# A change to a kernel

A Trainium2 kernel in raw Bass. Each change is traced through the code before it is run; then its result is given, and at the end why.

## The inputs

The reference program's inputs, by name, type and shape:

~~~text
x: float32 [1, 256, 256]
ctx_1024: float32 [1, 4096, 256]
mask_Bx1xS2_bk0: bool [1, 1, 4096]
mask_Bx1xSxS2_bf1: bool [1, 1, 256, 4096]
L0_xattn_W_out: float32 [256, 256]
L0_xattn_scale: float32 []
L0_xattn_log_C: float32 []
L0_attn_w_qkv: float32 [768, 256]
L0_attn_b_qkv: float32 [768]
L0_attn_qn_w: float32 [16]
L0_attn_kn_w: float32 [16]
L0_attn_w_proj: float32 [256, 256]
L0_attn_b_proj: float32 [256]
L0_ffn_weight: float32 [256, 256]
L1_xattn_Wq: float32 [256, 256]
L1_xattn_bq: float32 [256]
L1_xattn_Wk: float32 [256, 256]
L1_xattn_bk: float32 [256]
L1_xattn_Wv: float32 [256, 256]
L1_xattn_bv: float32 [256]
L1_xattn_Wo: float32 [256, 256]
L1_xattn_bo: float32 [256]
L1_attn_Wq: float32 [16, 64, 256]
L1_attn_bq: float32 [16, 64]
L1_attn_Wk: float32 [16, 64, 256]
L1_attn_bk: float32 [16, 64]
L1_attn_Wv: float32 [16, 64, 256]
L1_attn_bv: float32 [16, 64]
L1_attn_proj: float32 [1024, 256]
L1_ffn_g1: float32 [256]
L1_ffn_g2: float32 [256]
L1_ffn_Wq: float32 [256, 256]
L1_ffn_Wkc: float32 [64, 256]
L1_ffn_Wvc: float32 [64, 256]
L1_ffn_Wo: float32 [256, 256]
L1_ffn_Wr: float32 [8, 256]
L1_ffn_expert_bias: float32 [8]
L1_ffn_sW1: float32 [256, 256]
L1_ffn_sW2: float32 [256, 256]
L1_ffn_sW3: float32 [256, 256]
L1_ffn_eW1: float32 [8, 256, 256]
L1_ffn_eW2: float32 [8, 256, 256]
L1_ffn_eW3: float32 [8, 256, 256]
~~~

## The kernel

This version passes the check below. Parts that the changes do not touch are left out, as marked.

~~~python
from contextlib import ExitStack
import numpy as np
import concourse.bass as bass
from concourse import mybir
F32 = mybir.dt.float32
BF16 = mybir.dt.bfloat16
I32 = mybir.dt.int32
U8 = mybir.dt.uint8
ALU = mybir.AluOpType
ACT = mybir.ActivationFunctionType
AX = mybir.AxisListType
P = 128
S = 256
D = 256
S2 = 4096
H = 16
DH = D // H
QT = S // P
KT = D // P
NCH = S2 // P
UNIT_CH = NCH // 2
UNIT_KEYS = UNIT_CH * P
GROUP_CH = 4
GROUPS = UNIT_CH // GROUP_CH
PARTS = 3
MAXROW = 96
LOROW = MAXROW + PARTS
STACK = LOROW + DH
STACK0 = MAXROW + DH
KSPLIT = 1024
# ... lines 31 to 33 left out
E_DH = 64
# ... lines 35 to 47 left out
    def sb(self, name, shape, dt=F32):
        t = self.ctx.enter_context(self.nc.sbuf_tensor("sb_" + name, shape, dt))
        return t
    def sem(self, name):
        if name not in self.sems:
            self.sems[name] = self.ctx.enter_context(self.nc.semaphore(name))
        return self.sems[name]
class Order:
    def __init__(self, eng, sem, count):
        self.eng, self.sem, self.count = eng, sem, count
# ... lines 58 to 62 left out
def allocate(k):
    nc = k.nc
    k.kd0 = nc.dram_tensor("k_parts_l0", [8, P // DH, PARTS, DH, KSPLIT], BF16, kind="Internal").ap()
    k.kd1 = nc.dram_tensor("k_parts_l1", [H, PARTS * DH, S2], BF16, kind="Internal").ap()
    k.qd = nc.dram_tensor("q_parts", [2, PARTS, D, S], BF16, kind="Internal").ap()
    k.ps = k.ctx.enter_context(nc.psum_tensor("ps", [P, 8, 512], F32))
    k.x = k.sb("x", [P, QT, D])
    k.ident = k.sb("ident", [P, P])
    k.ident_bf = k.sb("ident_bf", [P, P], BF16)
    k.quad_sum = k.sb("quad_sum", [P, 32])
# ... lines 73 to 83 left out
    k.o_nat = k.sb("o_nat", [P, QT, D])
# ... lines 85 to 87 left out
    k.q_p = k.sb("q_p", [P, PARTS, KT, S], BF16)
    k.q_all = k.sb("q_all", [P, H, S], BF16)
    k.q_st = k.sb("q_st", [P, 2, S], BF16)
    k.k_st = k.sb("k_st", [P, 4, UNIT_KEYS], BF16)
# ... lines 92 to 94 left out
    k.probs = k.sb("probs", [P, 2, UNIT_KEYS // P, S])
    k.acc_sb = k.sb("acc_sb", [P, 2, S])
    k.rec = k.sb("rec", [P, 2, QT])
# ... lines 98 to 107 left out
    k.w1_o = k.sb("w1_o", [P, KT, D])
    k.b1_qo = k.sb("b1_qo", [P, 2, D])
    k.any_keep = k.sb("any_keep", [P, QT])
# ... lines 111 to 117 stand in the diff
    k.q_m = k.sb("q_m", [P, 2, S], BF16)
# ... lines 119 to 124 stand in the diff
    at = [0]
    def carve(n):
        at[0] += n
        return k.early[:, at[0] - n:at[0]]
# ... lines 129 to 156 left out
    k.inv = k.sb("inv", [P, 2 * H])
# ... lines 158 to 163 left out
    k.a_q = k.sb("a_q", [P, QT, D], BF16)
    k.a_qT = k.sb("a_qT", [P, KT, S], BF16)
    flat = lambda t, dims: t.rearrange(f"p {dims} -> p ({dims})")
# ... lines 167 to 172 stand in the diff
    k.kT_self = pf[:, 6144:6656].rearrange("p (t n) -> p t n", t=KT)
    k.v_self = pf[:, 6656:7680].rearrange("p (t h n) -> p t h n", t=KT, h=H)
    qa = flat(k.q_all[:, :, :], "h q").bitcast(F32)
# ... lines 176 to 178 left out
    k.e_kT = k.k_st[:, :, :].rearrange("p s n -> p (s n)").bitcast(F32)[:, 0:E_T * S].rearrange("p (t q) -> p t q", q=S)
# ... lines 180 to 243 left out
def store_q_parts(k, sp, layer):
    split, stored = k.sem("q_split"), k.sem("q_stored")
    sp.wait_ge(split, 1)
    for p in range(PARTS):
        sp.dma_start(k.qd[layer, p].rearrange("(t r) q -> r t q", t=KT), k.q_p[:, p]).then_inc(stored, 16)
Q_LOADS = 2 * PARTS + 1
def load_q_stack(k, sp, layer):
    stored, loaded = k.sem("q_stored"), k.sem("q_loaded")
    sp.wait_ge(stored, 16 * PARTS)
    rows = [(r * DH, r // 2) for r in range(2 * PARTS)] + [(LOROW, 0)]
    for row, p in rows:
        sp.dma_start(k.q_all[row:row + DH, :, :],
                     k.qd[layer, p].rearrange("(h d) q -> d h q", d=DH)).then_inc(loaded, 16)
    assert len(rows) == Q_LOADS
def load_k_unit(k, sp, kd, h, half, slot, loaded):
    ks = slice(half * UNIT_KEYS, (half + 1) * UNIT_KEYS)
    for r in range(PARTS):
        sp.dma_start(k.k_st[2 * DH * r:2 * DH * (r + 1), slot, :], kd[h, 0:2 * DH, ks]).then_inc(loaded, 16)
    sp.dma_start(k.k_st[LOROW:STACK, slot, :], kd[h, 2 * DH:3 * DH, ks]).then_inc(loaded, 16)
K_LOADS = PARTS + 1
def load_early_weights(k, sp):
# ... lines 265 to 267 left out
    sp.dma_start(k.b_qkv0[:, :], i["L0_attn_b_qkv"].unsqueeze(0).to_broadcast([P, 3 * D])).then_inc(w2, 16)
    sp.dma_start(k.b_proj0[:, :], i["L0_attn_b_proj"].unsqueeze(0).to_broadcast([P, D])).then_inc(w2, 16)
    sp.dma_start(k.w_qkn[:, 0, :], i["L0_attn_qn_w"].unsqueeze(0).to_broadcast([P, DH])).then_inc(w2, 16)
    sp.dma_start(k.w_qkn[:, 1, :], i["L0_attn_kn_w"].unsqueeze(0).to_broadcast([P, DH])).then_inc(w2, 16)
# ... lines 272 to 274 left out
    sp.dma_start(k.b1_qo[:, 0, :], i["L1_xattn_bq"].unsqueeze(0).to_broadcast([P, D])).then_inc(w2, 16)
    sp.dma_start(k.b1_qo[:, 1, :], i["L1_xattn_bo"].unsqueeze(0).to_broadcast([P, D])).then_inc(w2, 16)
    sp.dma_start(k.w_proj0[:, :, :], i["L0_attn_w_projT"].rearrange("(t p) n -> p t n", p=P)).then_inc(w2, 16)
W2_LOADS = 12
def load_ctx_pair(k, eng, n, loaded):
    eng.dma_start(k.v_pairs[:, n], k.i["ctx_by_pair"][:, n]).then_inc(loaded, 16)
# ... lines 281 to 283 left out
def load_block(k, eng, n, blk):
    eng.dma_start(blk[:, n % 3], k.i["ctxT_blocks"][n]).then_inc(k.sem(f"ctxT_in{n % 3}"), 16)
# ... lines 286 to 298 left out
def load_k0_unit(k, sp, unit, slot, loaded):
    rows = unit.rearrange("b s d n -> (s d) b n")
    dst = k.k_st[:, slot, :].rearrange("p (b n) -> p b n", n=KSPLIT)
    for r in range(PARTS):
        sp.dma_start(dst[2 * DH * r:2 * DH * (r + 1)], rows[0:2 * DH]).then_inc(loaded, 16)
    sp.dma_start(dst[MAXROW:STACK0], rows[2 * DH:3 * DH]).then_inc(loaded, 16)
# ... lines 305 to 316 left out
def stage_cross0(k):
    nc, i = k.nc, k.i
    probs = k.probs[:, :, :, :]
# ... lines 320 to 323 left out
    k_in = [k.sem(f"a_k_in{j}") for j in range(4)]
# ... lines 325 to 328 left out
    blk = late[:, PARTS * KSPLIT:2 * PARTS * KSPLIT].rearrange("p (b n) -> p b n", n=KSPLIT)
    def scores_bank(g):
        return k.ps[:, 2 * (g % 2):2 * (g % 2) + 2, :].rearrange("p b (c q) -> p (b c) q", q=S)
    def turned(n):
        return k.ps[0:STACK0, 6 + n % 2, :].bitcast(BF16)
# ... lines 334 to 343 left out
    with nc.Block() as block:
        @block.sync
        def _(sp):
# ... lines 347 to 364 left out
            def body(it, more):
                for j in range(4):
                    if more:
                        sp.wait_ge(s["scores"], it * 16 + 4 * (j + 1))
# ... lines 369 to 522 left out
        def _(pe):
            t = nc.tensor
            def turn(n):
                if n == 0:
                    pe.wait_ge(s["q_rows"], 2)
                if n >= 2:
                    pe.wait_ge(s["q_stack"], n - 1)
                for h in range(4):
                    if 4 * n + h < 2:
                        continue
                    for q in range(QT):
                        last = t.transpose(turned(n)[:, (h * QT + q) * P:(h * QT + q + 1) * P],
                                           k.q_rows[:, q * (H - 2) + 4 * n + h - 2, :], k.ident_bf[:, :])
                last.then_inc(s["q_turned"], 1)
            def qk(it, j, g, first):
                u = 4 * it + j
                if first and j == 0:
                    if g == 0:
                        pe.wait_ge(s["q_first"], 1)
                    if g % 2 == 0:
                        pe.wait_ge(first_in[g // 2], 16 * FIRST_LOADS)
                elif g == 0:
                    pe.wait_ge(k_in[j], 16 * K_LOADS * (it if j == 0 else it + 1))
                    if j % 2 == 0 and not first:
                        pe.wait_ge(s["staged"], u - 2)
                if not (first and j == 0 and g < 2):
                    pe.wait_ge(s["tanh"], 4 * u + g - 1)
                out = scores_bank(g)
                for c in range(GROUP_CH):
                    n = GROUP_CH * g + c
                    last = t.matmul(out[:, c, :], k.k_st[0:STACK0, j, n * P:(n + 1) * P], k.q_st[0:STACK0, j // 2, :],
                                    start=True, stop=True)
                last.then_inc(s["scores"], 1)
            def pv(it, j, c, first):
                b = j // 2
                if c == 0:
                    pe.wait_ge(s["exp"], 4 * it + j + 1)
                    if first:
                        if j == 0:
                            pe.wait_ge(s["keep"], 3)
                        pe.wait_ge(s["v_first"], 1 + b)
                    elif j % 2 == 0:
                        pe.wait_ge(s["o_read"], 2 * it + b - 1)
                for m in range(4):
                    ch = 4 * c + m
                    last = t.matmul(k.ps[32 * m:32 * m + 32, 4 + b, 0:S], k.v_st[:, b, (j % 2) * UNIT_CH + ch, :],
                                    probs[:, j % 2, ch, :], start=(j % 2 == 0 and c == 0), stop=(j % 2 == 1 and c == 3))
                if c == 3:
                    last.then_inc(s["pv"], 1)
            def sel(h, b):
                pe.wait_ge(s["acc_copied"], h + 1)
                for q in range(QT):
                    last = t.matmul(k.ps[:, 4 + b, S + 32 * q:S + 32 * (q + 1)], k.acc_sb[:, b, q * P:(q + 1) * P],
                                    k.quad_sum[:, :], start=True, stop=True)
                last.then_inc(s["sel"], 1)
            def project(it, j, first, second=False):
# ... lines 579 to 598 left out
                else:
                    for m in range(2):
                        ch = 2 * (j - 2) + m
# ... lines 602 to 650 left out
        def _(dve):
            v = nc.vector
            def split_k(it, j, first):
                n = 4 * it + j
                base = 6 * it + 3 * j
                src = k.ps[:, 6 + j, :]
# ... lines 657 to 690 left out
            def copy_acc(h, b):
                dve.wait_ge(s["pv"], 2 * h + 2)
                v.tensor_copy(k.acc_sb[:, b, :], k.ps[:, 4 + b, 0:S]).then_inc(s["acc_copied"], 1)
            def normalise(h, b):
                o = k.ps[:, 4 + b, S:S + 32 * QT].rearrange("p (q n) -> p q n", q=QT)
                dve.wait_ge(s["sel"], h + 1)
                v.reciprocal(k.rec[:, b, :], o[:, :, DH]).then_inc(s["rec"], 1)
                dve.wait_ge(s["rec"], h + 1)
                v.tensor_tensor(k.o_nat[:, :, bass.ds(h * DH, DH)], o[:, :, 0:DH],
                                k.rec[:, b, :].unsqueeze(2).to_broadcast([P, QT, DH]), ALU.mult).then_inc(s["o_read"], 1)
# ... lines 701 to 713 left out
            def turned_to_stack(n):
                h0 = 2 if n == 0 else 4 * n
                dve.wait_ge(s["q_turned"], n + 2)
                v.tensor_copy(k.q_all[0:STACK0, h0:4 * n + 4, :].rearrange("p h q -> p (h q)"),
                              turned(n)[:, (h0 - 4 * n) * S:4 * S]).then_inc(s["q_stack"], 1)
# ... lines 719 to 721 left out
            v.tensor_tensor(blk[:, 0], blk[:, 0], parts[:, 0, 0], ALU.subtract).then_inc(s["first_res"], 1)
# ... lines 723 to 727 left out
            v.tensor_tensor(parts[:, 0, 2], blk[:, 0], parts[:, 0, 1], ALU.subtract).then_inc(k.sem("k0_split"), 1)
# ... lines 729 to 772 left out
def keep_busy(k, n, bank, cols=2 * D):
    for _ in range(n):
        k.nc.tensor.matmul(k.ps[:, bank, 0:cols], k.ones_sq[:, :], k.w1_o[:, :, :].rearrange("p t n -> p (t n)")[:, 0:cols], start=True, stop=True)
def update_pe(k, pe, tag, src, n_k, w, turn, norm=True):
    if turn:
        transpose_rows(k, k.o_nat, 0, k.sem(tag + "_oT_ps"))
        keep_busy(k, 1, 3, D)
    pe.wait_ge(k.sem(tag + "_oT"), 1)
    rows_linear(k, src, n_k, w, None, 1, k.sem(tag + "_y"))
# ... lines 782 to 785 left out
def update_dve(k, dve, link, tag, bias, turn, norm=True):
# ... lines 787 to 800 left out
    def __init__(self, k, pairs, causal, q_of, k_of, v_of, out_of, scores, turned, interleave=1, joined=False):
# ... lines 802 to 804 left out
        self.scores, self.turned = scores, turned
# ... lines 806 to 812 left out
def small_pe(k, pe, a, ahead_of_values=None):
    t = k.nc.tensor
    s = {n: k.sem("small_" + n) for n in ("S", "exp", "pn", "PT", "PT_copied", "out")}
    def scores(n):
        heads, q = a.pairs[n]
        nk = a.tiles(q) * P
        if n >= 2:
            pe.wait_ge(s["exp"], 2 * (a.base + n - 1))
# ... lines 821 to 827 left out
    def turn(n):
        q = a.pairs[n][1]
        pe.wait_ge(s["pn"], 2 * (a.base + n + 1))
        if n >= 2:
            pe.wait_ge(s["PT_copied"], a.base + n - 1)
        for e in range(2):
            for c in range(a.tiles(q)):
                last = t.transpose(a.turned(n)[:, (2 * e + c) * P:(2 * e + c + 1) * P],
                                   k.sp_rows[:, n % 2, e, c * P:(c + 1) * P], k.ident[:, :])
        last.then_inc(s["PT"], 1)
# ... lines 838 to 859 left out
def small_act(k, act, a):
    sc = k.nc.scalar
    s = {n: k.sem("small_" + n) for n in ("max", "exp", "PT", "PT_copied", "out")}
    def copy_turned(n):
# ... lines 864 to 868 left out
        sc.activation(k.sp_T[:, n % 2, :].rearrange("p (e m) -> p e m", e=2)[:, :, 0:nk],
                      a.turned(n).rearrange("p (e m) -> p e m", e=2)[:, :, 0:nk], ACT.Copy).then_inc(s["PT_copied"], 1)
    for n, (_, q) in enumerate(a.pairs):
# ... lines 872 to 875 left out
        for e in range(2):
            sc.activation(k.sp_rows[:, n % 2, e, 0:nk], a.scores(n)[:, e, 0:nk], ACT.Exp,
                          bias=k.nmax[:, 2 * n + e:2 * n + e + 1],
                          accum_out=k.sums[:, 2 * n + e:2 * n + e + 1]).then_inc(s["exp"], 1)
# ... lines 880 to 882 left out
def small_dve(k, dve, a, beside=None):
    v = k.nc.vector
    s = {n: k.sem("small_" + n) for n in ("S", "max", "exp", "pn", "inv")}
    def row_max(n):
# ... lines 887 to 889 left out
        v.tensor_reduce(k.nmax[:, 2 * n:2 * n + 2], a.scores(n)[:, :, 0:nk], AX.X, ALU.max, negate=True).then_inc(s["max"], 1)
    row_max(0)
    row_max(1)
    for n, (_, q) in enumerate(a.pairs):
        nk = a.tiles(q) * P
        dve.wait_ge(s["exp"], 2 * (a.base + n + 1))
        v.reciprocal(k.inv[:, 2 * n:2 * n + 2], k.sums[:, 2 * n:2 * n + 2]).then_inc(s["inv"], 1)
        dve.wait_ge(s["inv"], a.base + n + 1)
        for e in range(2):
            v.tensor_scalar(k.sp_rows[:, n % 2, e, 0:nk], k.sp_rows[:, n % 2, e, 0:nk],
                            k.inv[:, 2 * n + e:2 * n + e + 1], None, ALU.mult).then_inc(s["pn"], 1)
# ... lines 901 to 904 left out
def stage_self0(k):
    nc = k.nc
    vec, sc, t = nc.vector, nc.scalar, nc.tensor
    quad = lambda h: slice(32 * (h // 2 % 4), 32 * (h // 2 % 4) + 32)
    half = lambda h: slice(64 * (h // 4 % 2), 64 * (h // 4 % 2) + 64)
    att = Small(k, [((h, h + 4), q) for h0 in (0, 2, 8, 10) for q in range(QT) for h in (h0, h0 + 1)], False,
                q_of=lambda h, q: k.q_four[half(h), h % 4, h // 8, q * P:(q + 1) * P],
                k_of=lambda h, nk: k.kT_self[half(h), h // 8, 0:nk],
                v_of=lambda h, c: k.v_self[:, c, h, :],
                out_of=lambda h, q, r: k.ps[quad(h), 4, h // 8 * S + q * P:h // 8 * S + (q + 1) * P],
                scores=lambda n: k.ps[:, 2 * (n % 2):2 * (n % 2) + 2, 0:S],
                turned=lambda n: k.ps[:, 6 + n % 2, :], joined=True)
    with nc.Block() as block:
        @block.sync
# ... lines 919 to 926 stand in the diff
        @block.gpsimd
        def _(pool):
# ... lines 929 to 931 left out
            for q in range(QT):
                pool.wait_ge(k.sem("b_qk_rows"), q + 1)
                heads = lambda a: a[:, q, :].rearrange("p (s h d) -> p s h d", s=2, d=DH)
                nc.gpsimd.tensor_tensor(heads(k.qk_w), heads(k.qk), k.w_qkn[:, :, :].unsqueeze(2).to_broadcast([P, 2, H, DH]),
# ... lines 936 to 974 left out
        def _(act):
# ... lines 976 to 980 left out
            for q in range(QT):
                act.wait_ge(k.sem("b_qk_rows"), q + 1)
                sc.activation(k.qk_sq[:, q, :], k.qk[:, q, :], ACT.Square).then_inc(k.sem("b_sq"), 1)
            mask_rows(1)
            act.wait_ge(k.sem("b_qkT"), 1)
            for e in range(2):
                sc.activation(k.q_four[:, e].rearrange("p c q -> p (c q)"), k.ps[:, 0, :], ACT.Copy, scale=k.four_mask[:, e:e + 1]).then_inc(k.sem("b_qkT_in"), 1)
            small_act(k, act, att)
        @block.vector
        def _(dve):
# ... lines 991 to 1005 left out
            for q in range(QT):
                dve.wait_ge(k.sem("b_qk"), q + 1)
                vec.tensor_tensor(k.qk[:, q, :], k.ps[:, 3 + q, :], k.b_qkv0[:, 0:2 * D], ALU.add).then_inc(k.sem("b_qk_rows"), 1)
# ... lines 1009 to 1019 left out
            vec.tensor_reduce(k.masked_f[:, :], k.mask_sum[:, :], AX.X, ALU.add).then_inc(k.sem("d_masked_sum"), 1)
            dve.wait_ge(k.sem("b_v"), 1)
            dve.wait_ge(k.sem("b_v_z"), 1)
            for e in range(2):
                of_par = lambda a: a.rearrange("p (j e d) -> p j e d", e=2, d=DH)[:, :, e, :]
                vec.tensor_tensor(k.v_self.rearrange("p t (j e) n -> p t j (e n)", e=2)[:, :, :, 48 * e:48 * e + DH],
                                  k.ps[:, 5, :].rearrange("p (t j e d) -> p t j e d", t=QT, e=2, d=DH)[:, :, :, e, :],
                                  of_par(k.b_qkv0[:, 2 * D:3 * D]).unsqueeze(1).to_broadcast([P, QT, H // 2, DH]), ALU.add).then_inc(k.sem("b_v_in"), 1)
# ... lines 1028 to 1038 left out
def split_rows1(vec, link, src, dst, done):
    n = dst.shape[1]
    pair = lambda m: dst[:, :, 2 * m * DH:2 * (m + 1) * DH].rearrange("p h (r c) -> p h r c", r=2)
    one = lambda m: dst[:, :, 2 * m * DH:2 * m * DH + DH]
    twice = src.unsqueeze(2).to_broadcast([P, n, 2, DH])
    link(vec.tensor_copy(pair(0), twice))
    link(vec.tensor_tensor(src, src, one(0), ALU.subtract))
    link(vec.tensor_copy(pair(1), twice))
    link(vec.tensor_tensor(src, src, one(1), ALU.subtract))
    link(vec.tensor_copy(dst[:, :, LOROW:STACK], one(0)))
# ... lines 1049 to 1078 stand in the diff
        body(0, True, False)
# ... lines 1080 to 1109 stand in the diff
            link = Order(pool, k.sem("pool_order"), k.pool_ordered).link
            link(g.memset(k.v_st[:, :, :, :], 0.0))
# ... lines 1112 to 1118 stand in the diff
            def m_parts(h, b):
                ops = 3 * h
                neg, res, out = k.m_neg[:, b], k.m_res[:, b], k.m_parts[:, b]
# ... lines 1122 to 1128 left out
                g.tensor_tensor(out[:, :, 2], res, out[:, :, 1], ALU.subtract).then_inc(s["m_parts"], 1)
# ... lines 1130 to 1133 left out
            m_parts(0, 0)
            m_parts(1, 1)
            pool.wait_ge(s["q_stack"], H // 4)
            with pool.Fori(1, H // 2) as it:
                stage(2 * it, 0, False)
                m_parts(2 * it, 0)
                stage(2 * it + 1, 1, False)
                m_parts(2 * it + 1, 1)
        @block.scalar
# ... lines 1143 to 1149 stand in the diff
                sc.activation(k.q_all[0:STACK, h0:4 * n + 4, :].rearrange("p h q -> p (h q)"), turned(n)[:, (h0 - 4 * n) * S:4 * S], ACT.Copy
# ... lines 1151 to 1176 stand in the diff
        @block.tensor
        def _(pe):
            t = nc.tensor
# ... lines 1180 to 1186 stand in the diff
                pe.wait_ge(s["copies"], 1)
                for h in range(4):
                    if 4 * n + h < 2:
                        continue
                    for q in range(QT):
                        last = t.transpose(turned(n)[:, (h * QT + q) * P:(h * QT + q + 1) * P],
                                           k.q_rows1[:, FIRST_ROWS + q * (H - 2) + 4 * n + h - 2, :], k.ident_bf[:, :])
                last.then_inc(s["q_turned"], 1)
# ... lines 1195 to 1251 stand in the diff
                        pe.wait_ge(s["acc_copied"], h)
                for m in range(GROUP_CH):
# ... lines 1254 to 1267 stand in the diff
                pe.wait_ge(k.sem("c_aq"), 1)
                o = k.ps[:, 2, :].bitcast(BF16)
                for q in range(QT):
                    for c in range(KT):
                        last = t.transpose(o[:, c * S + q * P:c * S + (q + 1) * P], k.a_q[:, q, c * P:(c + 1) * P], k.ident_bf[:, :])
# ... lines 1273 to 1280 left out
                keep_busy(k, 2, 6)
                pe.wait_ge(s["rows"], 1)
# ... lines 1283 to 1291 stand in the diff
                m_turn(0, 0, True)
                def body(it, first, last):
# ... lines 1294 to 1343 stand in the diff
                all_heads(True)
            with pe.Else():
                all_heads(False)
        @block.vector
        def _(dve):
            v = nc.vector
            link = Order(dve, k.sem("dve_order"), k.dve_ordered).link
# ... lines 1351 to 1367 stand in the diff
            dve.wait_ge(k.sem("c_xn0"), QT)
            link(v.tensor_reduce(k.a_scale[:, :], k.xn[:, :, :], AX.X, ALU.max, apply_absolute_value=True))
            link(v.tensor_scalar(k.a_scale[:, :], k.a_scale[:, :], 1e-8, None, ALU.add))
            link(v.reciprocal(k.a_inv[:, :], k.a_scale[:, :]))
# ... lines 1372 to 1395 left out
            for idx in range(n_m):
                m_read(0, 0, idx)
            m_all(0, 0)
            for idx in range(M_AHEAD):
# ... lines 1400 to 1416 stand in the diff
    for n, name in enumerate(("Wq", "Wk", "Wv")):
        sp.dma_start(k.e_w[:, n], i[f"L1_attn_{name}T"].rearrange("(t p) n -> p t n", p=P)).then_inc(done, 16)
# ... lines 1419 to 1421 left out
    sp.dma_start(k.e_bv, i["L1_attn_bv_row"].to_broadcast([P, 2 * E_T * E_DH])).then_inc(done, 16)
# ... lines 1423 to 1425 left out
    for half in range(2):
# ... lines 1427 to 1432 left out
    sp.dma_start(k.f_be, i["L1_ffn_expert_bias"].unsqueeze(0).to_broadcast([P, N_EXP])).then_inc(done, 16)
def rms_norm(k, dve, link, src, done):
# ... lines 1435 to 1440 left out
    for t in range(QT):
        v.tensor_scalar(k.xn[:, t, :], src[:, t, :], k.rs_y[:, t:t + 1], None, ALU.mult).then_inc(done, 1)
# ... lines 1443 to 1447 left out
def stage_self1(k):
    nc, i = k.nc, k.i
    v, sc, t = nc.vector, nc.scalar, nc.tensor
    by_two = lambda heads: [((h, h + 1), q) for h in range(0, heads, 2) for q in range(QT)]
    half = lambda h: slice(E_DH * (h % 2), E_DH * (h % 2) + E_DH)
    two_banks = lambda n: k.ps[:, 2 * (n % 2):2 * (n % 2) + 2, 0:S]
    turned = lambda n: k.ps[:, 6 + n % 2, :]
    causal = Small(k, by_two(2 * E_T), True,
# ... lines 1456 to 1459 left out
                   scores=two_banks, turned=turned, interleave=2)
    latent = Small(k, by_two(F_H), False,
# ... lines 1462 to 1465 left out
                   scores=two_banks, turned=turned)
# ... lines 1467 to 1478 left out
    with nc.Block() as block:
# ... lines 1480 to 1595 left out
        def _(act):
# ... lines 1597 to 1606 left out
            sc.activation(k.e_kT[:, 0, :], k.ps[:, 5, 0:S], ACT.Copy).then_inc(k.sem("f_qkv"), 1)
            act.wait_ge(k.sem("f_proj"), 3)
            sc.activation(k.f_v, k.ps[:, 6, 0:2 * E_DH].rearrange("p (t n) -> p t n", t=KT), ACT.Copy).then_inc(k.sem("f_qkv"), 1)
            small_act(k, act, latent)
            def gate(n):
# ... lines 1612 to 1614 left out
                sc.activation(k.f_tanh[:, n % 2, :], k.ps[:, n % 2, :], ACT.Tanh, scale=0.5).then_inc(k.sem("g_tanh"), 1)
# ... lines 1616 to 1623 left out
        def _(dve):
# ... lines 1625 to 1638 left out
            def copy_out(bank):
                dve.wait_ge(k.sem("small_out"), causal.base + 4 * (bank + 1))
                v.tensor_copy(k.e_oT.rearrange("p (b g) i c -> p b (g i c)", b=4)[:, bank, :], k.ps[:, 4 + bank % 2, :]).then_inc(k.sem("e_oT"), 1)
# ... lines 1642 to 1778 left out
~~~

## The check

Each version is built for the chip and then run in the instruction-level simulator with its race detector on. The run must end, and the outputs must be finite and agree with the reference within bounds. A version can fail by a data race, a semaphore race, a deadlock, NaN or inf, wrong values, a read of memory that it has not written, or a refusal by the build. The simulator fills memory that was never written with NaN and refuses most reads of bytes that still belong to an earlier tile. The race detector takes semaphore waits and drains, with what follows from them, as order. Queue order serves between TensorE's matmuls and transposes, except in the row-tile case below; on another engine it does not order a compute instruction's write after an earlier compute instruction's read, whatever the distance. It also counts as data races, when nothing orders them, two engines on one PSUM bank and 32-partition quadrant, reads included; two matmuls from different row tiles of one tiling mode into one bank and quadrant; and two Pool instructions in which different Q7 cores both read or both write the same 16 partitions, the cores being counted from each operand's start partition. A wait on an engine's compute instruction covers its earlier compute instructions. Most reads of SBUF or PSUM bytes last written under another tensor's name are refused, padding included.

## Change 1, to the kernel above

~~~diff
--- before.py
+++ after.py
@@ -111,7 +111,7 @@
     k.mask_sum = k.sb("mask_sum", [P, QT])
     k.masked_f = k.sb("masked_f", [P, 1])
     k.masked_i = k.sb("masked_i", [1, 1], I32)
-    k.m_blk = k.sb("m_blk", [P, 2, QT, S2 // 512])
+    k.m_blk = k.sb("m_blk", [P, 2, QT, S2 // 1024])
     k.m_neg = k.sb("m_neg", [P, 2, QT])
     k.m_res = k.sb("m_res", [P, 2, QT])
     k.m_parts = k.sb("m_parts", [P, 2, QT, PARTS], BF16)
@@ -119,6 +119,7 @@
     vf = k.v_rows[:, :, :].rearrange("p c d -> p (c d)")
     k.mask_bias = vf[:, 0:4096].bitcast(BF16).rearrange("p (t n) -> p t n", t=QT)
     k.q_rows1 = vf[:, 4096:6144].bitcast(BF16)[:, 0:QT * H * STACK].rearrange("p (h c) -> p h c", c=STACK)
+    k.k_m = vf[:, 4096:6144].bitcast(BF16).rearrange("p (b n) -> p b n", b=2)
     k.mask_u8 = vf[:, 4096:6144].bitcast(U8).rearrange("p (t n) -> p t n", t=QT)
     k.early = k.sb("early", [P, 8192])
     k.bias_rows = k.sb("bias_rows", [P, 4 * D])
@@ -167,6 +168,7 @@
     pf = flat(k.probs[:, :, :, :], "b c q")
     k.qk_w = pf[:, 0:1024].rearrange("p (t n) -> p t n", t=QT)
     k.q_four = pf[:, 1024:3072].rearrange("p (e c q) -> p e c q", e=4, c=KT)
+    k.o_raw = flat(k.q_p[:, :, :, :], "s t q").bitcast(F32)[:, 0:QT * H * (DH + 1)].rearrange("p (t h c) -> p t h c", t=QT, h=H)
     k.ones_bf = k.q_p.rearrange("p s t q -> p (s t q)")[MAXROW:LOROW, 0:1024]
     k.qk = pf[:, 4096:5120].rearrange("p (t n) -> p t n", t=QT)
     k.qk_sq = pf[:, 5120:6144].rearrange("p (t n) -> p t n", t=QT)
@@ -919,8 +921,8 @@
         def _(sp):
             sp.dma_start(k.mask_u8, k.i["mask_Bx1xSxS2_bf1"].rearrange("a b (t p) n -> p (a b t) n", p=P)).then_inc(k.sem("d_mask_in"), 16)
             for h in range(2):
-                for quarter in range(4):
-                    load_k1_quarter(k, sp, h, h, quarter, k.sem(f"d_k_in{h}{quarter}"))
+                for piece in range(3):
+                    load_k1_piece(k, sp, h, h, piece, k.sem(f"d_k_in{h}{piece}"))
             sp.dma_start(k.k_st[MAXROW:LOROW, :, :].rearrange("p s (a b) -> p (s a) b", b=1024),
                          k.ones_bf.unsqueeze(1).to_broadcast([PARTS, 8, 1024])).then_inc(k.sem("w2_in"), 16)
             sp.wait_ge(k.sem("w2_in"), 16 * (W2_LOADS + 1))
@@ -1049,30 +1051,34 @@
     vec.tensor_copy(pair(2), twice).then_inc(done, 1)
 K_LOADS1 = PARTS + 1
 QUARTER = S2 // 4
-def load_k1_quarter(k, sp, h, b, quarter, loaded):
-    src = k.kd1[h, :, quarter * QUARTER:(quarter + 1) * QUARTER]
-    dst = k.k_st[:, 2 * b + quarter // 2, quarter % 2 * QUARTER:(quarter % 2 + 1) * QUARTER]
+PIECES1 = ((0, QUARTER), (QUARTER, QUARTER), (UNIT_KEYS, UNIT_KEYS))
+def load_k1_piece(k, sp, h, b, piece, loaded):
+    key0, n = PIECES1[piece]
+    src = k.kd1[h, :, key0:key0 + n]
+    dst = k.k_st[:, 2 * b + key0 // UNIT_KEYS, key0 % UNIT_KEYS:key0 % UNIT_KEYS + n]
     for r in range(PARTS):
         sp.dma_start(dst[2 * DH * r:2 * DH * (r + 1), :], src[0:2 * DH, :]).then_inc(loaded, 16)
     sp.dma_start(dst[LOROW:STACK, :], src[2 * DH:3 * DH, :]).then_inc(loaded, 16)
 def stage_cross1(k):
     nc = k.nc
     groups = 2 * GROUPS
-    m_blocks = S2 // 512
-    n_m = QT * m_blocks
-    M_AHEAD = 4
-    ACC_BANK, M_BANK, M_BANKS = 4, 5, 3
-    SEL_TURN = n_m - M_AHEAD
+    units = 2 * groups
+    n_m = QT * S2 // 1024
+    M_AHEAD = 2
+    ACC_BANK, M_BANK, FIRST_BANK = 3, 4, 4
+    SCORE_BANKS = (0, 1, 2) * 5 + (0,)
+    TURN_BANK = 1
+    HALF_ROWS = 64
     FIRST_ROWS = 2 * QT
     q_rest = k.xn.rearrange("p t d -> p (t d)")[:, 0:QT * (H - 2) * DH].rearrange("p (h d) -> p h d", d=DH)
     probs = k.probs[:, :, :, :].rearrange("p b (g c) q -> p (b g) c q", c=GROUP_CH)
     s = {n: k.sem("d_" + n) for n in (
         "scores", "exp", "pv", "q_staged", "v_staged", "m_scores", "m_read", "m_neg", "m_ops", "m_parts",
         "m_turned", "m_rows", "acc_copied", "sel", "rec", "o_read", "rows", "copies", "q_turned", "q_first", "q_stack")}
-    k_in = [[k.sem(f"d_k_in{b}{n}") for n in range(4)] for b in range(2)]
+    k_in = [[k.sem(f"d_k_in{b}{n}") for n in range(3)] for b in range(2)]
     qm_in = [k.sem(f"d_qm_in{b}") for b in range(2)]
-    def scores_bank(g):
-        return k.ps[:, 2 * (g % 2):2 * (g % 2) + 2, :].rearrange("p b (c q) -> p (b c) q", q=S)
+    def scores_bank(u):
+        return k.ps[:, SCORE_BANKS[u], :].rearrange("p (c q) -> p c q", q=S)
     def turned(n):
         return k.ps[0:STACK, n, :].bitcast(BF16)
     def pairs_of_heads(eng, body):
@@ -1080,30 +1086,34 @@
         with eng.Fori(1, H // 2 - 1) as it:
             body(it, False, False)
         body(H // 2 - 1, False, True)
-    def m_bank(turn):
-        return M_BANK + turn % M_BANKS
-    def m_turn_of(idx):
-        return idx - M_AHEAD if idx >= M_AHEAD else SEL_TURN + 1 + idx
-    def m_beside(it, b, n0, n1, last):
-        if n1 <= n_m - M_AHEAD:
-            exists, head, idx0 = not (last and b == 1), ((it, 1) if b == 0 else (it + 1, 0)), M_AHEAD
+    sums_of_parts = k.ps[:, ACC_BANK, S:S + 32 * QT].rearrange("p (q n) -> p q n", q=QT)
+    def m_banks(idx):
+        return slice(M_BANK + 2 * (idx % 2), M_BANK + 2 * (idx % 2) + 2)
+    def m_beside(it, b, n, last):
+        if n < n_m - M_AHEAD:
+            exists, head, idx = not (last and b == 1), ((it, 1) if b == 0 else (it + 1, 0)), M_AHEAD + n
         else:
-            exists, head, idx0 = not last, (it + 1, b), M_AHEAD - n_m
-        return [(head[0], head[1], idx0 + n) for n in range(n0, n1)] if exists else []
+            exists, head, idx = not last, (it + 1, b), M_AHEAD + n - n_m
+        return (head[0], head[1], idx) if exists else None
     with nc.Block() as block:
         @block.sync
         def _(sp):
             def load_q(h, b):
-                sp.dma_start(k.q_m[0:MAXROW, b, :], k.q_all[0:MAXROW, h, :]).then_inc(qm_in[b], 16)
+                for row in (0, HALF_ROWS):
+                    sp.dma_start(k.q_m[row:row + HALF_ROWS, b, :], k.q_all[0:HALF_ROWS, h, :]).then_inc(qm_in[b], 16)
+            def load_k_m(h, b):
+                for row in (HALF_ROWS, HALF_ROWS + 2 * DH):
+                    sp.dma_start(k.k_m[row:row + 2 * DH, b, :], k.kd1[h, 0:2 * DH, UNIT_KEYS:S2]).then_inc(qm_in[b], 16)
             load_late_weights(k, sp)
             sp.wait_ge(s["q_stack"], H // 4)
             with sp.Fori(1, H // 2) as it:
                 for b in range(2):
                     sp.wait_ge(s["m_read"], n_m * 2 * it + n_m * (b - 1))
                     load_q(2 * it + b, b)
-                    for quarter in range(4):
-                        sp.wait_ge(s["scores"], 16 * it - 16 + 8 * b + 2 * (quarter + 1))
-                        load_k1_quarter(k, sp, 2 * it + b, b, quarter, k_in[b][quarter])
+                    load_k_m(2 * it + b, b)
+                    for piece in range(3):
+                        sp.wait_ge(s["scores"], 2 * units * it - 2 * units + units * b + (4, 8, 16)[piece])
+                        load_k1_piece(k, sp, 2 * it + b, b, piece, k_in[b][piece])
         @block.gpsimd
         def _(pool):
             g = nc.gpsimd
@@ -1112,7 +1122,7 @@
             link(g.memset(k.v_st[:, :, :, DH], 1.0))
             def stage(h, b, fresh):
                 if not fresh:
-                    pool.wait_ge(s["scores"], groups * h - groups)
+                    pool.wait_ge(s["scores"], units * h - units)
                     g.tensor_copy(k.q_st[0:STACK, b, :], k.q_all[0:STACK, h, :]).then_inc(s["q_staged"], 1)
                     pool.wait_ge(s["pv"], groups * h - groups)
                 g.tensor_copy(k.v_st[:, b, :, 0:DH], k.v_proj[:, :, bass.ds(h * DH, DH)]).then_inc(s["v_staged"], 1)
@@ -1143,7 +1153,7 @@
         def _(act):
             sc = nc.scalar
             act.wait_ge(s["q_turned"], 1)
-            sc.activation(k.q_st[0:STACK, :, :].rearrange("p b q -> p (b q)"), turned(ACC_BANK)[:, 0:2 * S], ACT.Copy).then_inc(s["q_first"], 1)
+            sc.activation(k.q_st[0:STACK, :, :].rearrange("p b q -> p (b q)"), turned(FIRST_BANK)[:, 0:2 * S], ACT.Copy).then_inc(s["q_first"], 1)
             for n in range(H // 4):
                 h0 = 2 if n == 0 else 4 * n
                 act.wait_ge(s["q_turned"], n + 2)
@@ -1151,26 +1161,31 @@
                               ).then_inc(s["q_stack"], 1)
             def body(it, first, last):
                 for b in range(2):
-                    for g in range(groups):
-                        n = 16 * it + 8 * b + g
-                        act.wait_ge(s["scores"], n + 1)
-                        if not (first and b == 0):
-                            act.wait_ge(s["pv"], n - groups + 1)
-                        sc.activation(probs[:, g], scores_bank(g), ACT.Exp).then_inc(s["exp"], 1)
-                        if g == 0 and not (first and b == 0):
-                            copy_acc(2 * it + b - 1, 1 - b)
+                    h = 2 * it + b
+                    if not (first and b == 0):
+                        copy_acc(h - 1, 1 - b)
+                    for u in range(units):
+                        act.wait_ge(s["scores"], units * h + u + 1)
+                        if u % 2 == 0 and not (first and b == 0):
+                            act.wait_ge(s["pv"], groups * h - groups + u // 2 + 1)
+                        sc.activation(probs[:, u // 2, 2 * (u % 2):2 * (u % 2) + 2, :], scores_bank(u), ACT.Exp).then_inc(s["exp"], 1)
+                        if u == 6 and not (first and b == 0):
+                            copy_out(h - 1)
                     if not (last and b == 1):
-                        m_rows(2 * it + b + 1, 1 - b, first and b == 0)
+                        m_rows(h + 1, 1 - b, first and b == 0)
             def m_rows(h, b, fresh=False):
                 act.wait_ge(s["m_turned"], h + 1)
                 if fresh:
                     act.wait_ge(s["q_first"], 1)
                 else:
                     act.wait_ge(s["q_staged"], h - 1)
-                sc.activation(k.q_st[MAXROW:LOROW, b, :], k.ps[MAXROW:LOROW, 0, 0:S], ACT.Copy).then_inc(s["m_rows"], 1)
+                sc.activation(k.q_st[MAXROW:LOROW, b, :], k.ps[MAXROW:LOROW, TURN_BANK, 0:S], ACT.Copy).then_inc(s["m_rows"], 1)
             def copy_acc(h, b):
                 act.wait_ge(s["pv"], groups * h + groups)
                 sc.activation(k.acc_sb[:, b, :], k.ps[:, ACC_BANK, 0:S], ACT.Copy).then_inc(s["acc_copied"], 1)
+            def copy_out(h):
+                act.wait_ge(s["sel"], h + 1)
+                sc.activation(k.o_raw[:, :, bass.ds(h, 1), :], sums_of_parts[:, :, 0:DH + 1].unsqueeze(2), ACT.Copy).then_inc(s["o_read"], 1)
             m_rows(0, 0, True)
             pairs_of_heads(act, body)
             copy_acc(H - 1, 1)
@@ -1180,7 +1195,7 @@
             def turn_first():
                 for h in range(2):
                     for q in range(QT):
-                        last = t.transpose(turned(ACC_BANK)[:, (h * QT + q) * P:(h * QT + q + 1) * P],
+                        last = t.transpose(turned(FIRST_BANK)[:, (h * QT + q) * P:(h * QT + q + 1) * P],
                                            k.q_rows1[:, q * 2 + h, :], k.ident_bf[:, :])
                 last.then_inc(s["q_turned"], 1)
             def turn(n):
@@ -1195,57 +1210,60 @@
             def m_scores(it, b, idx, masked, first, begin=False):
                 h = 2 * it + b
                 blk, q = divmod(idx, QT)
-                quarter = idx // 4
+                fresh = first and h < 2
                 if idx == 0 and begin:
                     pe.wait_ge(s["q_first"], 1)
+                    pe.wait_ge(k_in[b][2], 16 * K_LOADS1)
                 elif idx == 0:
-                    pe.wait_ge(qm_in[b], 16 * it)
+                    pe.wait_ge(qm_in[b], 64 * it)
                 if idx % 4 == 0:
-                    pe.wait_ge(k_in[b][quarter], 16 * K_LOADS1 * (it + 1))
-                bank_before = {0: -2, 1: -1, 2: -3, 3: 0, 4: 2, 5: 3, 6: 1}.get(idx, idx - M_BANKS)
-                if idx == 2 and not begin and not (first and b == 0):
-                    pe.wait_ge(s["o_read"], h - 2)
-                elif not (begin and b == 0 and idx < 3):
-                    pe.wait_ge(s["m_read"], n_m * h + bank_before + 1)
-                o = k.ps[:, m_bank(m_turn_of(idx)), :]
-                key0 = (blk % (m_blocks // 2)) * 512
-                qs = k.q_st if first and h < 2 else k.q_m
-                last = t.matmul(o, qs[0:MAXROW, b, q * P:(q + 1) * P],
-                                k.k_st[0:MAXROW, 2 * b + blk // (m_blocks // 2), key0:key0 + 512], start=True, stop=not masked)
+                    pe.wait_ge(k_in[b][idx // 4], 16 * K_LOADS1 * (it + 1))
+                if not (begin and b == 0 and idx < 2):
+                    pe.wait_ge(s["m_read"], n_m * h + idx - 1)
+                out = k.ps[:, m_banks(idx), :]
+                key, qs = slice(blk * 512, (blk + 1) * 512), slice(q * P, (q + 1) * P)
+                if fresh:
+                    for half in range(2):
+                        last = t.matmul(out[:, half, :], k.q_st[0:MAXROW, b, qs], k.k_st[0:MAXROW, 2 * b + half, key],
+                                        start=True, stop=not masked)
+                else:
+                    t.matmul(out[:, 0, :], k.q_m[0:HALF_ROWS, b, qs], k.k_st[0:HALF_ROWS, 2 * b, key], start=True, stop=not masked)
+                    last = t.matmul(out[:, 1, :], k.q_m[HALF_ROWS:P, b, qs], k.k_m[HALF_ROWS:P, b, key], start=True, stop=not masked)
                 if masked:
-                    last = t.matmul(o, k.ident_bf[:, :], k.mask_bias[:, q, blk * 512:(blk + 1) * 512], start=False, stop=True)
+                    for half in range(2):
+                        key0 = half * UNIT_KEYS + blk * 512
+                        last = t.matmul(out[:, half, :], k.ident_bf[:, :], k.mask_bias[:, q, key0:key0 + 512], start=False, stop=True)
                 last.then_inc(s["m_scores"], 1)
             def m_turn(it, b, begin=False):
                 h = 2 * it + b
                 pe.wait_ge(s["m_parts"], h + 1)
                 if not begin:
-                    pe.wait_ge(s["exp"], groups * h - 1)
+                    pe.wait_ge(s["exp"], units * h - 2)
                 for q in range(QT):
-                    last = t.matmul(k.ps[MAXROW:LOROW, 0, q * P:(q + 1) * P], k.m_parts[:, b, q, :], k.ident_bf[:, :],
+                    last = t.matmul(k.ps[MAXROW:LOROW, TURN_BANK, q * P:(q + 1) * P], k.m_parts[:, b, q, :], k.ident_bf[:, :],
                                     start=True, stop=True)
                 last.then_inc(s["m_turned"], 1)
-            def qk(it, b, g, masked, first):
-                h, j = 2 * it + b, 2 * b + g // GROUPS
-                n = groups * h + g
-                if g == 0:
+            def qk(it, b, u, masked, first):
+                h, j = 2 * it + b, 2 * b + u // groups
+                if u == 0:
                     pe.wait_ge(s["m_rows"], h + 1)
-                if g % 2 == 0:
-                    pe.wait_ge(k_in[b][g // 2], 16 * K_LOADS1 * (it + 1))
-                if not (first and b == 0 and g < 2):
-                    pe.wait_ge(s["exp"], n - 1)
-                out = scores_bank(g)
-                for c in range(GROUP_CH):
-                    ch = GROUP_CH * (g % GROUPS) + c
+                if u in (0, 4, 8):
+                    pe.wait_ge(k_in[b][u // 4], 16 * K_LOADS1 * (it + 1))
+                if not (first and b == 0 and u < 3) and u != 1:
+                    pe.wait_ge(s["exp"], units * h + (u - 2 if u != 2 else -1) if u != 0 else units * h)
+                out = scores_bank(u)
+                for c in range(2):
+                    ch = 2 * (u % groups) + c
                     last = t.matmul(out[:, c, :], k.k_st[0:STACK, j, ch * P:(ch + 1) * P], k.q_st[0:STACK, b, :],
                                     start=True, stop=not masked)
                     if masked:
-                        ch = GROUP_CH * g + c
+                        ch = 2 * u + c
                         for q in range(QT):
                             last = t.matmul(out[:, c, q * P:(q + 1) * P], k.mask_bias[:, q, ch * P:(ch + 1) * P],
                                             k.ident_bf[:, :], start=False, stop=(q == QT - 1))
                 last.then_inc(s["scores"], 1)
             def pv(h, b, g, first):
-                pe.wait_ge(s["exp"], groups * h + g + 1)
+                pe.wait_ge(s["exp"], units * h + 2 * g + 2)
                 if g == 0:
                     pe.wait_ge(s["v_staged"], h + 1)
                     if not first:
@@ -1254,14 +1272,12 @@
                     last = t.matmul(k.ps[32 * m:32 * m + 32, ACC_BANK, 0:S], k.v_st[:, b, GROUP_CH * g + m, :], probs[:, g, m, :],
                                     start=(g == 0), stop=(g == groups - 1))
                 last.then_inc(s["pv"], 1)
-            def sel(h, b, m_read, o_read):
+            def sel(h, b, fresh):
                 pe.wait_ge(s["acc_copied"], h + 1)
-                pe.wait_ge(s["m_read"], m_read)
-                if o_read is not None:
-                    pe.wait_ge(s["o_read"], o_read)
+                if not fresh:
+                    pe.wait_ge(s["o_read"], h)
                 for q in range(QT):
-                    last = t.matmul(k.ps[:, m_bank(SEL_TURN), 32 * q:32 * (q + 1)], k.acc_sb[:, b, q * P:(q + 1) * P],
-                                    k.quad_sum[:, :], start=True, stop=True)
+                    last = t.matmul(sums_of_parts[:, q, :], k.acc_sb[:, b, q * P:(q + 1) * P], k.quad_sum[:, :], start=True, stop=True)
                 last.then_inc(s["sel"], 1)
             def all_heads(masked):
                 keep_busy(k, 4, 6, D)
@@ -1283,9 +1299,9 @@
                 turn_first()
                 for idx in range(n_m):
                     m_scores(0, 0, idx, masked, True, True)
-                    if idx in (10, 13):
-                        turn(2 * (idx // 3) - 6)
-                        turn(2 * (idx // 3) - 5)
+                    if idx in (4, 6):
+                        turn(idx - 4)
+                        turn(idx - 3)
                 for idx in range(M_AHEAD):
                     m_scores(0, 1, idx, masked, True, True)
                 pe.wait_ge(s["q_stack"], H // 4)
@@ -1294,50 +1310,53 @@
                     for b in range(2):
                         h = 2 * it + b
                         behind = not (first and b == 0)
-                        before = behind and not (first and b == 1)
-                        def m_some(n0, n1):
-                            for x in m_beside(it, b, n0, n1, last):
-                                m_scores(*x, masked, first)
+                        def m_next(n):
+                            at = m_beside(it, b, n, last)
+                            if at:
+                                m_scores(*at, masked, first)
+                        m_next(0)
+                        m_next(1)
                         if behind:
-                            pv(h - 1, 1 - b, groups - 2, not before)
-                            pv(h - 1, 1 - b, groups - 1, not before)
-                        m_some(0, 1)
+                            pv(h - 1, 1 - b, groups - 2, False)
+                        if behind:
+                            pv(h - 1, 1 - b, groups - 1, False)
                         qk(it, b, 0, masked, first)
-                        m_some(1, 4)
                         qk(it, b, 1, masked, first)
-                        m_some(4, 5)
                         qk(it, b, 2, masked, first)
-                        m_some(5, 6)
+                        m_next(2)
+                        if behind:
+                            sel(h - 1, 1 - b, first and b == 1)
+                        m_next(3)
+                        qk(it, b, 3, masked, first)
+                        qk(it, b, 4, masked, first)
+                        qk(it, b, 5, masked, first)
                         pv(h, b, 0, not behind)
                         pv(h, b, 1, not behind)
-                        m_some(6, 7)
-                        qk(it, b, 3, masked, first)
-                        m_some(7, 10)
-                        qk(it, b, 4, masked, first)
-                        m_some(10, 11)
-                        qk(it, b, 5, masked, first)
-                        m_some(11, 12)
+                        qk(it, b, 6, masked, first)
+                        m_next(4)
+                        m_next(5)
+                        qk(it, b, 7, masked, first)
+                        qk(it, b, 8, masked, first)
+                        qk(it, b, 9, masked, first)
                         pv(h, b, 2, not behind)
                         pv(h, b, 3, not behind)
-                        if behind:
-                            if last and b == 1:
-                                sel(h - 1, 1 - b, n_m * H, H - 2)
-                            else:
-                                sel(h - 1, 1 - b, n_m * (h + 1) + n_m - 2, None)
-                        m_some(12, 13)
-                        qk(it, b, 6, masked, first)
-                        m_some(13, 14)
-                        qk(it, b, 7, masked, first)
-                        m_some(14, 16)
+                        qk(it, b, 10, masked, first)
+                        qk(it, b, 11, masked, first)
+                        m_next(6)
+                        m_next(7)
+                        qk(it, b, 12, masked, first)
+                        qk(it, b, 13, masked, first)
                         pv(h, b, 4, not behind)
                         pv(h, b, 5, not behind)
+                        qk(it, b, 14, masked, first)
+                        qk(it, b, 15, masked, first)
                         if not (last and b == 1):
                             m_turn(*((it, 1) if b == 0 else (it + 1, 0)))
                 pairs_of_heads(pe, body)
                 for g in range(groups - 2, groups):
                     pv(H - 1, 1, g, False)
                 keep_busy(k, 1, 2, D)
-                sel(H - 1, 1, n_m * H, H - 1)
+                sel(H - 1, 1, False)
                 keep_busy(k, 1, 2, D)
             masked = pe.value_load(k.masked_i[0:1, 0:1], min_val=0, max_val=1)
             with pe.If(masked):
@@ -1351,17 +1370,25 @@
             def m_read(h, b, idx):
                 blk, q = divmod(idx, QT)
                 dve.wait_ge(s["m_scores"], n_m * h + idx + 1)
-                v.tensor_reduce(k.m_blk[:, b, q, blk:blk + 1], k.ps[:, m_bank(m_turn_of(idx)), :], AX.X, ALU.max).then_inc(s["m_read"], 1)
+                v.tensor_reduce(k.m_blk[:, b, q, blk:blk + 1], k.ps[:, m_banks(idx), :].rearrange("p b n -> p (b n)"), AX.X, ALU.max
+                                ).then_inc(s["m_read"], 1)
             def m_all(h, b):
                 dve.wait_ge(s["m_read"], n_m * h + n_m)
                 v.tensor_reduce(k.m_neg[:, b], k.m_blk[:, b], AX.X, ALU.max, negate=True).then_inc(s["m_neg"], 1)
-            def normalise(h, b):
-                o = k.ps[:, m_bank(SEL_TURN), 0:32 * QT].rearrange("p (q n) -> p q n", q=QT)
-                dve.wait_ge(s["sel"], h + 1)
-                v.reciprocal(k.rec[:, b, :], o[:, :, DH]).then_inc(s["rec"], 1)
-                dve.wait_ge(s["rec"], h + 1)
-                v.tensor_tensor(k.o_nat[:, :, bass.ds(h * DH, DH)], o[:, :, 0:DH],
-                                k.rec[:, b, :].unsqueeze(2).to_broadcast([P, QT, DH]), ALU.mult).then_inc(s["o_read"], 1)
+            def normalise():
+                inv = k.inv[:, :].rearrange("p (t h) -> p t h", t=QT)
+                dve.wait_ge(s["o_read"], H - 1)
+                v.reciprocal(inv[:, :, 0:H - 1], k.o_raw[:, :, 0:H - 1, DH]).then_inc(s["rec"], 1)
+                dve.wait_ge(s["rec"], 1)
+                for q in range(QT):
+                    v.tensor_tensor(k.o_nat[:, q, 0:(H - 1) * DH].rearrange("p (h d) -> p h d", d=DH), k.o_raw[:, q, 0:H - 1, 0:DH],
+                                    inv[:, q, 0:H - 1].unsqueeze(2).to_broadcast([P, H - 1, DH]), ALU.mult)
+            def normalise_last():
+                dve.wait_ge(s["sel"], H)
+                v.reciprocal(k.rec[:, 1, :], sums_of_parts[:, :, DH]).then_inc(s["rec"], 1)
+                dve.wait_ge(s["rec"], 2)
+                v.tensor_tensor(k.o_nat[:, :, (H - 1) * DH:D], sums_of_parts[:, :, 0:DH],
+                                k.rec[:, 1, :].unsqueeze(2).to_broadcast([P, QT, DH]), ALU.mult)
             dve.wait_ge(k.sem("b_y"), 1)
             link(v.tensor_tensor(k.x[:, :, :].rearrange("p t d -> p (t d)"), k.x[:, :, :].rearrange("p t d -> p (t d)"), k.ps[:, 1, :], ALU.add))
             layer_norm(k, dve, link, k.x, k.xn, k.sem("c_xn0"))
@@ -1400,17 +1427,15 @@
                 m_read(1, 1, idx)
             def body(it, first, last):
                 for b in range(2):
-                    h = 2 * it + b
-                    for mit, mb, idx in m_beside(it, b, 0, SEL_TURN, last):
-                        m_read(2 * mit + mb, mb, idx)
-                        if idx == n_m - 1:
-                            m_all(2 * mit + mb, mb)
-                    if not (first and b == 0):
-                        normalise(h - 1, 1 - b)
-                    for mit, mb, idx in m_beside(it, b, SEL_TURN, n_m, last):
-                        m_read(2 * mit + mb, mb, idx)
+                    for n in range(n_m):
+                        at = m_beside(it, b, n, last)
+                        if at:
+                            m_read(2 * at[0] + at[1], at[1], at[2])
+                            if at[2] == n_m - 1:
+                                m_all(2 * at[0] + at[1], at[1])
             pairs_of_heads(dve, body)
-            normalise(H - 1, 1)
+            normalise()
+            normalise_last()
 def load_late_weights(k, sp):
     i = k.i
     done = k.sem("e_w_in")
~~~

### Trace

1. Hunks in order.
- `m_blk` last dim 8 → 4.
- New `k_m`: bf16 view of `vf[:, 4096:6144]`, `[P, 2, 2048]`, the bytes of `q_rows1` and `mask_u8`.
- New `o_raw`: fp32 view of `q_p`, `[P, 2, 16, 17]`.
- `stage_self0` loads three pieces per head on `d_k_in{h}{piece}`.
- `PIECES1`, `load_k1_piece`; `units` 16, `n_m` 8, `M_AHEAD` 2, ACC bank 3, M banks 4-7, `FIRST_BANK` 4, score banks 0-2, `TURN_BANK` 1.
- `m_banks`, `m_beside` for one index; SP gains `load_k_m`, a doubled `load_q`, new `scores` waits.
- Pool `stage` waits in units.
- ACT: `q_first` from bank 4, exp per unit, `copy_acc` moved, new `copy_out` incrementing `o_read`.
- PE: `turn_first` to bank 4; `m_scores` writes two banks; `m_turn`, `qk`, `pv`, `sel` waits; body reordered; `sel` into bank 3.
- DVE: `m_read` over two banks; `normalise` deferred to the end.

2. Operands. `o_raw` needs 544 fp32 of the 768 in `q_p`; it fits, under the same tensor name. `copy_out` writes heads 0-14 before `normalise` reads them behind `o_read >= 15`; `normalise_last` follows it on DVE. The 64-row matmuls take both operands from partition 0 or both from 64, and write different banks, so no row-tile collision inside a pair. A repeat of `idx` parity uses the same tile per bank. The masked 128-row matmuls are another tiling mode.

3. Is the max right with 64 rows? `q_st` rows are q0,q0,q1,q1,q2,q2 and `k_st` rows k0,k1 three times. `k_m` rows 64-127 hold k0,k1,k0,k1 against `q_m` rows 64-127 = q0,q0,q1,q1. Only the q2 terms drop. The max is a shift that cancels in the normalisation, so a slight error is harmless.

4. DMA counts. `qm_in[b]` gains 4×16 = 64 per trip, and PE waits `64 * it`: equal. `k_m` covers keys 2048-4095, key slices `blk*512` with blk 0-3 fit 2048. `idx` 0 waits piece 0 (keys 0-1023), `idx` 4 piece 1. Fresh heads: head 0 and head 1 are both begun with `begin=True`, which waits piece 2. SP's piece waits for h = 2·it+b are 16(h-2)+4, +8, +16: units 0-3, 4-7, 8-15 of head h-2 read those keys. The `m_read >= 8(h-1)` wait covers head h-2's max matmuls on `q_m`, `k_m`, `k_st`. `k_m` overwrites `q_rows1` after `q_stack >= 4`, which follows all turns.

5. Can SP stall PE? In body h, `m_next(6)` (head h+2, idx 0) needs `m_read >= 8(h+1)`, met at `m_next(5)` of body h-1, and `scores >= 16h+4`, met by `qk` 3 earlier in body h. `m_next(2)` of body h+1 is idx 4 of head h+2 and needs `scores >= 16h+8`, long issued. Every wait points backwards in PE order.

6. M banks. `m_read >= 8h+idx-1` means read number 8h+idx-2, the previous user of the same pair, is done. h=1, idx 0: 7, the read of (0,6). DVE reads in the same `m_beside` order. Bank 4 holds the first transpose; idx 0 with `begin` waits `q_first`, so ACT has left it. Idx 1 uses banks 6-7 with no wait; their earlier users (`keep_busy`, lines 1273 to 1280) are partly left out.

7. Score banks. u≥3 waits `exp >= 16h+u-2`, i.e. exp of unit u-3, same bank. u=15 and u=0 both use bank 0: u=0 waits `16h`, all exps of head h-1. u=1 (bank 1) has no own wait but follows u=0, which waited `m_rows >= h+1`, the ACT read of `TURN_BANK`. `m_turn` waits `16h-2`, the exp of unit 13, the last bank-1 user; units 14, 15 are banks 2, 0. For h=0, `m_turn` follows `q_stack >= 4`, freeing banks 0-3.

8. `probs`. Exp of even u waits `pv >= 8(h-1)+u//2+1`, the pv of the same group one head back; odd u follows on ACT. `pv` g waits `16h+2g+2`, both units. In PE order qk 0-5 precede pv 0, 1; qk 6-9 precede pv 2, 3; qk 10-13 precede pv 4, 5; no pv waits on a later qk.

9. ACT order against PE. ACT body h opens with `copy_acc(h-1)`, waiting `pv >= 8h`: pv(h-1, 6), (h-1, 7), at the top of PE body h, need exps of head h-1, all earlier on ACT. `qk(h,0)` needs `m_rows(h)`, issued at the end of ACT body h-1, which needs `m_turn(h)` at the end of PE body h-1. `m_parts(h)` depends on `m_all(h)`, after `m_next(5)` of body h-1, and on Pool's `stage(h)` waits `scores >= 16(h-1)`, `pv >= 8(h-1)`, met at the top of body h-1. No cycle appears here.

10. In the head loop, bank 3 now has three users: `pv` (columns 0-255, all four quadrants), `sel` (256-319), ACT reads. `sel(h-1)` waits `acc_copied >= h` and `o_read >= h-1`: both earlier ACT reads are finished. Its `start=True` clears the bits before `pv(h,0)` restarts the group, and no `sel` falls between pv 0 and pv 7 of a head.

11. Does `copy_out(h-1)` meet a `pv` write? It reads `sums_of_parts`, bank 3, all 128 partitions. It sits on ACT after the exp of u=6 and waits only `sel >= h`. Take h=1: PE issues `sel(0)`, qk 3-5, `pv(1,0)`, `pv(1,1)`, `qk 6`. Exp 6 waits `scores >= 23`, from qk 6; the Trainium skill, "TensorE: Matmul & The Clock Gate", states that matmuls end in program order, so pv 0 and 1 are done before the copy.

12. The later side. PE continues `m_next(4)`, `(5)`, qk 7, 8, 9, `pv(1,2)`, `pv(1,3)`. Waits: qk 7 `exp >= 21`, qk 8 `22`, qk 9 `exp >= 16+7 = 23`, the exp of u=6, which precedes `copy_out`. `pv(1,2)` waits `16+6 = 22`, weaker still. So `pv(1,2)` writes bank 3 knowing only that exp 6 finished, which is the moment ACT starts `copy_out(0)`. Only `pv(1,3)`, waiting `24` (exp of u=7), is ordered after the copy. The `m_read` waits come from DVE, which has seen no ACT event after exp 6. `o_read >= 1` is first waited by `sel(1)`, a head later. The line before `for m in range(GROUP_CH)` is the g == 0 `acc_copied` wait, and no hidden line lies between. The Trainium skill, "PSUM — Partial Sum Buffer", says disjoint columns of one bank and quadrant still collide.

13. The tail. `copy_out(14)` falls in body 15 with the same gap; `sel(15)` waits `acc_copied >= 16`, `o_read >= 15`. DVE's `normalise_last` reads bank 3 after `sel >= 16`, with no further user. The final multiplies carry no increment and rely on the block's end.

14. Weighing. Counts, shapes and waits close in steps 2-10, and no refusal or cycle shows in the printed lines. The pair `copy_out(h-1)` on ACT and `pv(h, 2)` on PE touches bank 3 in all quadrants with no wait either way, for every h from 1 to 15, independent of schedule for a detector that goes by waits. The run should stop at h=1 with a PSUM bank race.

Verdict before the run: it fails with a data race (chance of passing: 4 in 100).

### Result

The version failed with a data race.

~~~text
PsumBankConflict: PSUM bank conflict (core 0): PE WRITE(ps) and the earlier Activation READ(ps) both use PSUM bank 3, partitions 0-31, and nothing orders them: the earlier instruction is Activation instruction #262 and engine PE is only synchronized with Activation instructions through #261.
Prior Instruction I-2651 : ACT Activation wait:S[d_sel]>=1 out=[dt.float32@sb_q_p_set:[[768, 128], [272, 2], [1, 17]]] in=[dt.float32@ps_set+1792:[[4096, 128], [32, 2], [1, 17]], 0, 1, 0] func=ActivationFunctionType.Copy  update:S[d_o_read]++1
Current Instruction I-4760 :  PE Matmult wait:S[d_exp]>=22 out=[dt.float32@ps_set+1536:[[4096, 32], [1, 256]]] in=[dt.float32@sb_probs_set+2048:[[8192, 128], [1, 256]], dt.float32@sb_v_st_set+1280:[[2048, 128], [1, 32]]] start_tensor_calc=False stop_tensor_calc=False tile_size=(128, 32) tile_position=(0, 0) 
~~~

## Trying a fix

Steps 11 and 12 found this fault. Activation #262 is `copy_out(0)`, reading bank 3 at +1792; the PE write at +1536 behind `d_exp>=22` is `pv(1, 2)`. PE knows Activation only through #261, the exp of `u == 6`. A repair can make `pv(h, 2)` wait for `o_read >= h`; later groups inherit it.

~~~diff
--- before.py
+++ after.py
@@ -1269,4 +1269,6 @@
                     if not first:
                         pe.wait_ge(s["acc_copied"], h)
+                if g == 2 and not first:
+                    pe.wait_ge(s["o_read"], h)
                 for m in range(GROUP_CH):
                     last = t.matmul(k.ps[32 * m:32 * m + 32, ACC_BANK, 0:S], k.v_st[:, b, GROUP_CH * g + m, :], probs[:, g, m, :],
~~~

`copy_out(h - 1)` brings `o_read` to h, so the bank 3 read ends before `pv(h, 2)`. It needs `sel(h - 1)` and `qk` 6 of head h, both earlier in PE order, so no cycle arises. Head 0 passes `first` as true and skips the wait. The increments all come from Activation in order. The remaining risk is a fault in the looped heads, the masked path or the deferred normalisation that the stop at head 1 hid. Chance of passing: 82 in 100.

The patched version passed the check.

The pass confirms that the wait on `o_read` closes the race and that no second fault stood behind it in this check; the patched version was not run on a chip. The patch cures the fault. It gives up the overlap of `copy_out(h - 1)` with `pv(h, 2)`. Issuing `pv(h, 2)` after `qk` 10, which waits `exp >= 16h+8`, would order them too.

## Why change 1 failed

The rule is the one that step 12 takes from the Trainium skill ("PSUM — Partial Sum Buffer"): two engines on one bank and quadrant need a wait, even at disjoint columns. Before the change, `pv` had bank 4 and the sums bank 5, where `sel` wrote and DVE read, so no `pv` could meet that read.

A chip would be harmed whenever the two overlap: that page reports `PSUM_COLLISION` and mostly wrong data for the reader.

The trace in hindsight. Step 12 decided it, and it holds: it named `copy_out(0)` against `pv(1,2)` and the wait of 22, as the message does, and 23 as PE's last knowledge of ACT.

Step 6 rested on left-out lines for earlier users of banks 6-7. Step 13 relied on the block's end for the final multiplies. Step 7 skipped u=2, whose wait `16h-1` covers unit 14 in bank 2. The failing run stopped at h=1, so it did not reach step 14's same gap for h = 2 to 15; the patched version ran through those heads with the added wait. The trace named no second fault, and none showed.

To carry over. When a change packs a second result into spare columns of a PSUM bank that a matmul group is accumulating in, check that each read of it by another engine is ordered against the next matmul into that bank and quadrant as well as the previous one. Compare PE's highest wait so far with the reader's position in its queue.
